# A change to a kernel

A Trainium2 kernel in raw Bass. Each change is traced through the code before it is run; then its result is given, and at the end why.

## The inputs

From the reference program:

~~~python
kernel_name = 'mk_dlrm_tower_d1_rec_r8_2e50d0'
~~~

The reference program's inputs, by name, type and shape:

~~~text
dense_ctx: float32 [2048, 16]
ids: int32 [2048, 27]
tbl_0: float32 [1250, 128]
tbl_1: float32 [12500, 128]
tbl_2: float32 [1000, 128]
tbl_3: float32 [1000, 128]
tbl_4: float32 [1250, 128]
tbl_5: float32 [1250, 128]
tbl_6: float32 [1000, 128]
tbl_7: float32 [1000, 128]
tbl_8: float32 [1000, 128]
tbl_9: float32 [125000, 128]
tbl_10: float32 [12500, 128]
tbl_11: float32 [12500, 128]
tbl_12: float32 [1000, 128]
tbl_13: float32 [12500, 128]
tbl_14: float32 [1250, 128]
tbl_15: float32 [12500, 128]
tbl_16: float32 [1000, 128]
tbl_17: float32 [1250, 128]
tbl_18: float32 [1250, 128]
tbl_19: float32 [1000, 128]
tbl_20: float32 [12500, 128]
tbl_21: float32 [1250, 128]
tbl_22: float32 [1000, 128]
tbl_23: float32 [12500, 128]
tbl_24: float32 [1000, 128]
tbl_25: float32 [12500, 128]
tbl_26: float32 [1000, 128]
W_top1: float32 [367, 512]
b_top1: float32 [512]
W_top2: float32 [512, 256]
b_top2: float32 [256]
W_top3: float32 [256, 1]
~~~

## The kernel

This version passes the check below. Parts that the changes do not touch are left out, as marked.

~~~python
import concourse.bass as bass
from concourse import mybir
from contextlib import ExitStack
P = 128
BATCH, D = 2048, 128
FEATURES = 27
DENSE = 16
ONEHOT = [2, 3, 6, 7, 8, 12, 16, 19, 22, 24, 26]
GATHERED = [f for f in range(FEATURES) if f not in ONEHOT]
NG, NO = len(GATHERED), len(ONEHOT)
NO_FIRST = 7
LATE = ONEHOT[NO_FIRST:]
DMA_RING = 4096
BLK = 256
BLOCKS = BATCH // BLK
TILES = BLK // P
NT = BATCH // P
QUAD = 4
NQ = BLK // QUAD
PAD = P // QUAD
VOCAB = 1000
CHUNKS = 8
VP = VOCAB // CHUNKS
PART = 2
PARTS = CHUNKS // PART
MASK_RING = 5
IDB_RING = 3
GROUP = 4
NGR = NG // GROUP
NGR_FIRST = NGR + len(LATE) // GROUP
SLOTS = GATHERED + ONEHOT
SLOT = FEATURES
RING = 5
def looked_up(b):
    return NO if b > 0 else NO_FIRST
def pairs(b):
    return (looked_up(b) + 1) // 2
def lookup(b, f):
    return f if b == 0 else NO_FIRST + NO * (b - 1) + f
def pair(b, v):
    return v if b == 0 else pairs(0) + pairs(1) * (b - 1) + v
def groups(t):
    return NGR if t >= TILES else NGR_FIRST
def group(t, g):
    return NGR_FIRST * min(t, TILES) + NGR * max(t - TILES, 0) + g
def group_slot(g):
    return GROUP * g if g < NGR else NG + NO_FIRST
UNIT_Q = 8
UNITS = NQ // UNIT_Q
UNITS_TILE = UNITS // TILES
H1, H2 = 512, 256
M1, M2 = H1 // P, H2 // P
MLP_STEPS = M1 + M2 + 1
MLP_FREED = M2 + 1
STRIDE = FEATURES + 1
KMAX = 13
I_CHUNKS = [(0, 9), (9, 18), (18, 26)]
DENSE_HALF = DENSE // 2
DENSE_AT = 9 * KMAX
FAR_AT = 8 * KMAX
BIAS_AT = FAR_AT + 13
K_ROWS = [DENSE_AT + DENSE_HALF, DENSE_AT + DENSE_HALF, BIAS_AT + 1]
PARTS_UNTIL = [6, 12, 18, 24, 29, 34, 39, NO * PARTS]
SPLIT_Z_AT, LAYER1_AT, SPLIT_H1_AT, LAYER2_AT, LAYER3_AT = 3, (3, 4, 5, 6), (5, 7), 7, 0
LATE_LAYER2_AT, LATE_LAYER3_AT = 4, 5
GROUPS_AT = {0: [0], 1: [1], 2: [2], 3: [3, 4]}
FIRST_GROUPS_AT = {1: 0, 2: 1, 3: 2, 5: 3, 6: 4}
def unit_parts(u):
    return [(k // PARTS, k % PARTS) for k in range(PARTS_UNTIL[u - 1] if u > 0 else 0, PARTS_UNTIL[u])]
def build(nc, ids_gather, ids_onehot, dense, tables, w1, b1, w2, b2, w3, y):
    f32, f32r, i32 = mybir.dt.float32, mybir.dt.float32r, mybir.dt.int32
    ALU = mybir.AluOpType
    ACT = mybir.ActivationFunctionType
    dots_dram = nc.dram_tensor("dots_dram", (BLOCKS, P, FEATURES * NQ), f32).ap()
    with ExitStack() as ctx:
        def sb(name, shape, dt):
            return ctx.enter_context(nc.sbuf_tensor(name, shape, dt))
        def pb(name, shape):
            return ctx.enter_context(nc.psum_tensor(name, shape, f32))
        def sem(name):
            return ctx.enter_context(nc.semaphore(name))
# ... lines 82 to 88 left out
        dots = sb("dots", [P, 2, FEATURES * NQ], f32)
        zT = sb("zT", [P, 3, BLK], f32)
        z_hi = sb("z_hi", [P, 3, BLK], f32r)
        z_lo = sb("z_lo", [P, 3, BLK], f32r)
        w1_hi = sb("w1_hi", [P, 3, H1], f32r)
        w1_lo = sb("w1_lo", [P, 3, H1], f32r)
        w2_hi = sb("w2_hi", [P, M1, H2], f32r)
        w2_lo = sb("w2_lo", [P, M1, H2], f32r)
        w3_sb = sb("w3_sb", [P, M2], f32)
        b2_sb = sb("b2_sb", [P, M2], f32)
        h1_hi = sb("h1_hi", [P, M1, BLK], f32r)
        h1_lo = sb("h1_lo", [P, M1, BLK], f32r)
        h2 = sb("h2", [P, M2, BLK], f32)
# ... lines 102 to 104 left out
        STAGES = 6
        staged = [emb[0:VP, 1, k * CHUNKS * D:(k + 1) * CHUNKS * D] for k in range(STAGES)]
        w1_staged = dots[:, 1, 0:3 * H1].rearrange("p (c n) -> p c n", c=3)
        w2_staged = [zT[:, c, :] for c in range(3)] + [h2[:, 0, :]]
        samples = [emb[:, k, :].rearrange("p (b s) -> p b s", s=SLOT) for k in range(2)]
        Y_ROWS, Y_COLS = PAD * (QUAD - 1) + 1, BLK // QUAD
        y_sb = h2[0:Y_ROWS, 0, 0:Y_COLS]
        tile_ps = pb("tile_ps", [P, 2, 512])
        onehot_ps = pb("onehot_ps", [P, 2, 512])
        dots_ps = pb("dots_ps", [P, 2, 512])
        mlp_ps = pb("mlp_ps", [P, 2, 512])
# ... lines 116 to 131 left out
        tile_ps_empty = sem("tile_ps_empty")
        onehot_ps_empty = sem("onehot_ps_empty")
        dots_ps_full = sem("dots_ps_full")
        dots_ps_empty = sem("dots_ps_empty")
        mlp_ps_full = sem("mlp_ps_full")
        mlp_ps_empty = sem("mlp_ps_empty")
        dots_out = [sem(f"dots_out{k}") for k in range(2)]
        last_out = [sem(f"last_out{q}") for q in range(TILES)]
        z_in = [sem(f"z_in{c}") for c in range(3)]
        last_z_in = [sem(f"last_z_in{c}") for c in range(3)]
        dense_in = sem("dense_in")
        z_hi_ready = sem("z_hi_ready")
        z_split = sem("z_split")
# ... lines 145 to 148 left out
        ones_ready = sem("ones_ready")
        h1_hi_ready = sem("h1_hi_ready")
        h1_split = sem("h1_split")
        y_out = sem("y_out")
        block = ctx.enter_context(nc.Block())
        LAST = BLOCKS - 1
        LAST_HALF = FEATURES * NQ // TILES
        def dots_store(b, at, src, ng, s):
            dst = bass.AP(dots_dram.tensor, b * P * FEATURES * NQ + at + s * ng,
                          [[FEATURES * QUAD * ng, PAD], [QUAD * ng, FEATURES], [1, ng]])
            return dst, src[PAD * s:PAD * (s + 1), :].rearrange("p (j g) -> p j g", g=ng)
        def layer1_halves(b):
            if b < LAST:
                return [[mlp_ps[:, k, i * BLK:(i + 1) * BLK] for i in range(2)] for k in range(M1 // 2)]
            return [[ps[:, i, 0:BLK] for i in range(2)] for ps in (mlp_ps, onehot_ps)]
        def layer1_half(b, k):
            if b < LAST:
                return mlp_ps[:, k, :].rearrange("p (m b) -> p m b", m=2)
            return (mlp_ps, onehot_ps)[k][:, :, 0:BLK]
        @block.sync
        def _(sp):
            def load_idb(b, f):
                n = lookup(b, f)
                if n >= IDB_RING:
                    sp.wait_ge(mask_ready, PARTS * (n - IDB_RING + 1))
                sp.dma_start(idb[:, n % IDB_RING, :],
                             ids_onehot[f:f + 1, b * BLK:(b + 1) * BLK].broadcast_to([P, BLK])
                             ).then_inc(idb_in[n % IDB_RING], 16)
            def load_table(f):
                if f >= STAGES:
                    sp.wait_ge(lo_ready, f - STAGES + 1)
                for a, z in ((0, 112), (112, VP)):
                    sp.dma_start(staged[f % STAGES][a:z, :],
                                 tables[ONEHOT[f]].rearrange("(p c) d -> p (c d)", c=CHUNKS)[a:z, :]
                                 ).then_inc(table_in[f], 16)
            def load_weights():
                row = 0
                for c, rows_in in enumerate(K_ROWS[:2] + [BIAS_AT]):
                    sp.dma_start(w1_staged[0:rows_in, c, :], w1[row:row + rows_in, :]).then_inc(w1_in, 16)
                    row += rows_in
                sp.dma_start(w1_staged[BIAS_AT:BIAS_AT + 1, 2, :], b1).then_inc(w1_in, 16)
                for c in range(M1):
                    sp.dma_start(w2_staged[c], w2[c * P:(c + 1) * P, :]).then_inc(weights_in, 16)
                sp.dma_start(w3_sb[:, :], w3).then_inc(weights_in, 16)
                sp.dma_start(b2_sb[:, :], b2).then_inc(weights_in, 16)
            def load_dense(b):
                if b == 0:
                    sp.wait_ge(ones_ready, 1)
                else:
                    sp.wait_ge(z_split, 3 * b)
                sp.dma_start(zT[DENSE_AT:DENSE_AT + DENSE_HALF, 0:2, :],
                             dense[:, b * BLK:(b + 1) * BLK].rearrange("(c p) x -> p c x", c=2)
                             ).then_inc(dense_in, 16)
            def store_dots(b, at, src, ng, landed, samples_of_quad=range(QUAD)):
                for s in samples_of_quad:
                    sp.dma_start(*dots_store(b, at, src, ng, s)).then_inc(landed, 16)
            def load_z(b, at, cols, ng, arrived):
                row, first = QUAD * ng, b * P * FEATURES * NQ + at
                for c, (a, z) in enumerate(I_CHUNKS):
                    src = bass.AP(dots_dram.tensor, first + (STRIDE * a + 1) * row,
                                  [[row, KMAX], [STRIDE * row, z - a], [1, row]])
                    sp.dma_start(zT[0:(z - a) * KMAX, c, cols], src).then_inc(arrived[c], 16)
                src = bass.AP(dots_dram.tensor, first + (KMAX + 1) * row, [[STRIDE * row, 13], [1, row]])
                sp.dma_start(zT[FAR_AT:FAR_AT + 13, 2, cols], src).then_inc(arrived[2], 16)
            def store_y(b):
                sp.wait_ge(mlp_ps_empty, MLP_FREED * (b + 1))
                sp.dma_start(y[0:1, b * BLK:(b + 1) * BLK].rearrange("o (q n) -> (o q) n", q=QUAD),
                             h2[0:Y_ROWS:PAD, 0, 0:Y_COLS]).then_inc(y_out, 16)
            sp.dma_start(idx[:, :], ids_gather).then_inc(idx_in, 16)
            for f in range(IDB_RING):
                load_idb(0, f)
# ... lines 220 to 228 left out
            for b in range(BLOCKS):
                if b > 0:
                    sp.wait_ge(dots_ps_empty, UNITS * b)
                    store_dots(b - 1, 0, dots[:, (b - 1) % 2, :], NQ, dots_out[(b - 1) % 2])
                if b < LAST:
                    load_idb(b + 1, IDB_RING)
                if b > 0:
                    load_dense(b - 1)
                    sp.wait_ge(dots_out[(b - 1) % 2], 16 * QUAD * ((b - 1) // 2 + 1))
                    load_z(b - 1, 0, slice(0, BLK), NQ, z_in)
                if b < LAST:
                    load_idb(b + 1, IDB_RING + 1)
                if 2 <= b < LAST:
# ... lines 242 to 248 left out
            for q in range(TILES):
                sp.wait_ge(dots_ps_empty, UNITS * LAST + UNITS_TILE * (q + 1))
                store_dots(LAST, q * P * LAST_HALF, dots[:, LAST % 2, q * LAST_HALF:(q + 1) * LAST_HALF],
                           NQ // TILES, last_out[q], range(QUAD) if q == 0 else range(QUAD // 2))
                if q == 0:
                    load_dense(LAST)
                sp.wait_ge(last_out[q], 16 * QUAD)
                load_z(LAST, q * P * LAST_HALF, slice(q * P, (q + 1) * P), NQ // TILES,
                       z_in if q == 0 else last_z_in)
                if q == 0:
                    store_y(LAST - 2)
            store_y(LAST - 1)
            sp.wait_ge(y_out, 16 * LAST)
            store_y(LAST)
            sp.wait_ge(y_out, 16 * BLOCKS)
        @block.gpsimd
        def _(pool):
            nc.gpsimd.iota(cmp_i[:, :], pattern=[[1, CHUNKS]], base=0, channel_multiplier=CHUNKS
                           ).then_inc(cmp_iota, 1)
            nc.gpsimd.memset(ident[:, :], 0.0).then_inc(ident_zeroed, 1)
            pool.wait_ge(ident_zeroed, 1)
            nc.gpsimd.affine_select(out=ident[:, :], in_=ident[:, :], compare_op=ALU.not_equal, fill=1.0,
                                    base=0, pattern=[[-1, P]], channel_multiplier=1).then_inc(ident_ready, 1)
            pool.wait_ge(ident_ready, 1)
            pool.wait_ge(idx_in, 16)
            for t in range(NT):
                for g in range(groups(t)):
                    n = group(t, g)
                    if n >= RING:
                        pool.wait_ge(tile_ps_full, n - RING + 1)
                    for i in range(GROUP):
                        feature, at = SLOTS[group_slot(g) + i], GROUP * n + i
                        nc.gpsimd.indirect_dma_start(
                            rows[:, n % RING, i, :], None, tables[feature][:, :],
                            bass.IndirectOffsetOnAxis(idx[:, at:at + 1], 0)
                            ).then_inc(gathered[n % RING], 16)
        @block.scalar
        def _(act):
            def split_hi(f):
                act.wait_ge(table_in[f], 32)
                nc.scalar.copy(tab_hi[0:VP, f, :, :].rearrange("p c d -> p (c d)"), staged[f % STAGES]
                               ).then_inc(hi_ready, 1)
            def empty_onehot(b, v):
                a, z = 2 * v, min(2 * v + 2, looked_up(b))
                act.wait_ge(mask_used, PARTS * lookup(b, z))
                nc.scalar.copy(samples[b % 2][:, :, NG + a:NG + z],
                               onehot_ps[:, pair(b, v) % 2, 0:(z - a) * BLK].rearrange(
                                   "p (k b) -> p b k", k=z - a)
                               ).then_inc(onehot_ps_empty, 1)
            def empty_group(t, g):
                b, q, at = t // TILES, t % TILES, group_slot(g)
                n = group(t, g)
                act.wait_ge(tile_ps_full, n + 1)
                nc.scalar.copy(samples[b % 2][:, q * P:(q + 1) * P, at:at + GROUP],
                               tile_ps[:, n % 2, :].rearrange("p (k b) -> p b k", k=GROUP)
                               ).then_inc(tile_ps_empty, 1)
            def empty_dots(b, u):
                act.wait_ge(dots_ps_full, UNITS * b + u + 1)
                if u == 0 and b == 1:
                    act.wait_ge(w1_lo_ready, 1)
                if u == 0 and b >= 2:
                    act.wait_ge(dots_out[b % 2], 16 * QUAD * (b // 2))
                if b < LAST:
                    dst = dots[:, b % 2, :].rearrange("p (j g) -> p j g", g=NQ)
# ... lines 313 to 317 left out
                nc.scalar.copy(dst[:, :, at:at + UNIT_Q],
                               dots_ps[:, u % 2, 0:UNIT_Q * FEATURES].rearrange("p (c j) -> p j c", c=UNIT_Q)
                               ).then_inc(dots_ps_empty, 1)
            def relu1(b, k):
                act.wait_ge(mlp_ps_full, MLP_STEPS * b + 2 * k + 2)
                nc.scalar.activation(h1_hi[:, 2 * k:2 * k + 2, :], layer1_half(b, k), ACT.Relu
                                     ).then_inc(h1_hi_ready, 1)
            def relu2(b):
                if b > 0:
                    act.wait_ge(y_out, 16 * b)
                for m in range(M2 if b < LAST else M2 - 1):
                    act.wait_ge(mlp_ps_full, MLP_STEPS * b + M1 + m + 1)
                    nc.scalar.activation(h2[:, m, :], mlp_ps[:, m, 0:BLK], ACT.Relu, bias=b2_sb[:, m:m + 1]
                                         ).then_inc(mlp_ps_empty, 1)
            def empty_y(b):
                act.wait_ge(mlp_ps_full, MLP_STEPS * (b + 1))
                nc.scalar.copy(y_sb, mlp_ps[0:Y_ROWS, 0, 0:Y_COLS]).then_inc(mlp_ps_empty, 1)
            def split_w1_hi():
                act.wait_ge(w1_in, 16 * 4)
                for c in range(3):
                    moved = nc.scalar.copy(w1_hi[0:K_ROWS[c], c, :], w1_staged[0:K_ROWS[c], c, :])
                moved.then_inc(w1_hi_ready, 1)
            def split_w2_hi():
                act.wait_ge(weights_in, 16 * (M1 + 2))
                for c in range(M1):
                    moved = nc.scalar.copy(w2_hi[:, c, :], w2_staged[c])
                moved.then_inc(w2_hi_ready, 1)
# ... lines 345 to 354 left out
            for b in range(BLOCKS):
                for u in range(UNITS):
                    t = TILES * b + u // UNITS_TILE + 1
                    for g in GROUPS_AT[u % UNITS_TILE]:
                        if t < NT and g < groups(t):
                            if t == TILES and g == 0:
                                act.wait_ge(lo_ready, NO)
                            empty_group(t, g)
                    empty_dots(b, u)
                    if b < LAST:
                        for f, h in unit_parts(u):
                            if h == PARTS - 1 and (f % 2 == 1 or f == NO - 1):
                                if b == 0 and f == 1:
                                    act.wait_ge(lo_ready, NO)
                                empty_onehot(b + 1, f // 2)
                    if b == 0 and u == 4:
                        split_w1_hi()
                    if b == 0 and u == 5:
                        split_w2_hi()
                    if 1 < b < LAST and u == LAYER3_AT:
                        empty_y(b - 2)
                    if b == LAST and u == LATE_LAYER2_AT:
                        relu2(b - 2)
                    if b == LAST and u == LATE_LAYER3_AT:
                        empty_y(b - 2)
                    if 0 < b < LAST:
# ... lines 381 to 383 left out
                        if u == LAYER2_AT and b < LAST - 1:
                            relu2(b - 1)
            act.wait_ge(dots_ps_empty, UNITS * BLOCKS)
            for s in range(QUAD // 2, QUAD):
                act.dma_start(*dots_store(LAST, (TILES - 1) * P * LAST_HALF, dots[:, LAST % 2, (TILES - 1) * LAST_HALF:],
                                          NQ // TILES, s)).then_inc(last_out[TILES - 1], 16)
            for b in (LAST - 1, LAST):
                for k in range(M1 // 2):
                    relu1(b, k)
                relu2(b)
                empty_y(b)
        @block.vector
        def _(dve):
            def masks(b, f, h):
                k = lookup(b, f)
                if h == 0:
                    dve.wait_ge(idb_in[k % IDB_RING], 16 * (k // IDB_RING + 1))
                n = PARTS * k + h
                if n >= MASK_RING:
                    dve.wait_ge(mask_used, n - MASK_RING + 1)
                for c in range(PART):
                    at = h * PART + c
                    made = nc.vector.tensor_scalar(mask[0:VP, n % MASK_RING, c, :],
                                                   idb[0:VP, k % IDB_RING, :],
                                                   cmp[0:VP, at:at + 1], None, ALU.is_equal)
                made.then_inc(mask_ready, 1)
            def split_lo(f):
                dve.wait_ge(hi_ready, f + 1)
                nc.vector.tensor_tensor(
                    tab_lo[0:VP, f, :, :].rearrange("p c d -> p (c d)"), staged[f % STAGES],
                    tab_hi[0:VP, f, :, :].rearrange("p c d -> p (c d)").bitcast(f32),
                    ALU.subtract).then_inc(lo_ready, 1)
            def split_w1_lo():
                dve.wait_ge(w1_hi_ready, 1)
                for c in range(3):
                    made = nc.vector.tensor_tensor(w1_lo[0:K_ROWS[c], c, :], w1_staged[0:K_ROWS[c], c, :],
                                                   w1_hi[0:K_ROWS[c], c, :].bitcast(f32), ALU.subtract)
                made.then_inc(w1_lo_ready, 1)
            def split_w2_lo():
                dve.wait_ge(w2_hi_ready, 1)
                for c in range(M1):
                    made = nc.vector.tensor_tensor(w2_lo[:, c, :], w2_staged[c],
                                                   w2_hi[:, c, :].bitcast(f32), ALU.subtract)
                made.then_inc(w2_lo_ready, 1)
                dve.wait_ge(w2_lo_ready, 1)
                nc.vector.memset(zT[BIAS_AT // 32 * 32:P, 2, :], 1.0).then_inc(ones_ready, 1)
            def split_z(b, c):
                if c == 0:
                    dve.wait_ge(dense_in, 16 * (b + 1))
                dve.wait_ge(z_in[c], (32 if c == 2 else 16) * (b + 1))
                if b == LAST:
                    dve.wait_ge(last_z_in[c], 32 if c == 2 else 16)
                nc.vector.tensor_copy(z_hi[0:K_ROWS[c], c, :], zT[0:K_ROWS[c], c, :]
                                      ).then_inc(z_hi_ready, 1)
                dve.wait_ge(z_hi_ready, 3 * b + c + 1)
                nc.vector.tensor_tensor(z_lo[0:K_ROWS[c], c, :], zT[0:K_ROWS[c], c, :],
                                        z_hi[0:K_ROWS[c], c, :].bitcast(f32), ALU.subtract
                                        ).then_inc(z_split, 1)
            def split_h1(b, k):
                dve.wait_ge(h1_hi_ready, M1 // 2 * b + k + 1)
                lo, hi = [x[:, 2 * k:2 * k + 2, :] for x in (h1_lo, h1_hi)]
                nc.vector.scalar_tensor_tensor(lo, layer1_half(b, k), 0.0, hi.bitcast(f32), ALU.max,
                                               ALU.subtract).then_inc(h1_split, 1)
            def relu2_half():
                dve.wait_ge(mlp_ps_full, MLP_STEPS * LAST + M1 + M2)
                nc.vector.tensor_scalar(h2[:, 1, :], mlp_ps[:, 1, 0:BLK], b2_sb[:, 1:2], 0.0, ALU.add, ALU.max
                                        ).then_inc(mlp_ps_empty, 1)
            dve.wait_ge(cmp_iota, 1)
            nc.vector.tensor_copy(cmp[:, :], cmp_i[:, :]).then_inc(cmp_ready, 1)
            nc.vector.memset(dots_ps[:, :, :], 0.0).then_inc(dots_ps_zero, 1)
            dve.wait_ge(cmp_ready, 1)
            for f in range(NO_FIRST):
                for h in range(PARTS):
# ... lines 457 to 473 left out
                        split_w1_lo()
                    if b == 0 and u == 5:
                        split_w2_lo()
            for b in (LAST - 1, LAST):
                for c in range(3):
                    split_z(b, c)
                for k in range(M1 // 2):
                    split_h1(b, k)
            relu2_half()
        @block.tensor
        def _(pe):
            def onehot(b, f, h):
                n = pair(b, f // 2)
                if f % 2 == 0 and h == 0 and n >= 2:
                    pe.wait_ge(onehot_ps_empty, n - 1)
                if b == 0 and h == 0:
                    pe.wait_ge(lo_ready, f + 1)
                if b == 1 and h == 0 and f >= NO_FIRST:
                    pe.wait_ge(lo_ready, f + 1)
                out = onehot_ps[:, n % 2, f % 2 * BLK:(f % 2 + 1) * BLK]
                k = PARTS * lookup(b, f) + h
                pe.wait_ge(mask_ready, k + 1)
                for c in range(PART):
                    at = h * PART + c
                    nc.tensor.matmul(out, tab_hi[0:VP, f, at, :], mask[0:VP, k % MASK_RING, c, :],
                                     start=(at == 0), stop=False)
                    done = nc.tensor.matmul(out, tab_lo[0:VP, f, at, :], mask[0:VP, k % MASK_RING, c, :],
                                            start=False, stop=(at == CHUNKS - 1))
                done.then_inc(mask_used, 1)
            def tile_group(t, g):
                n = group(t, g)
                if n >= 2:
                    pe.wait_ge(tile_ps_empty, n - 1)
                pe.wait_ge(gathered[n % RING], 16 * GROUP * (n // RING + 1))
                for i in range(GROUP):
                    done = nc.tensor.transpose(tile_ps[:, n % 2, i * P:(i + 1) * P], rows[:, n % RING, i, :],
                                               ident[:, :])
                done.then_inc(tile_ps_full, 1)
            def dot_unit(b, u):
                n = UNITS * b + u
                if n >= 2:
                    pe.wait_ge(dots_ps_empty, n - 1)
                if u % UNITS_TILE == 0:
                    pe.wait_ge(tile_ps_empty, group(TILES * b + u // UNITS_TILE + 1, 0))
                    pe.wait_ge(onehot_ps_empty, pair(b + 1, 0))
                for i in range(UNIT_Q):
                    for s in range(QUAD):
                        sample = samples[b % 2][:, (u * UNIT_Q + i) * QUAD + s, 0:FEATURES]
                        done = nc.tensor.matmul(
                            dots_ps[PAD * s:PAD * s + FEATURES, u % 2, i * FEATURES:(i + 1) * FEATURES],
                            sample, sample, start=True, stop=True)
                done.then_inc(dots_ps_full, 1)
            def product(out, w_hi, w_lo, x_hi, x_lo, first, last):
                nc.tensor.matmul(out, w_hi, x_hi, start=first, stop=False)
                nc.tensor.matmul(out, w_lo, x_hi, start=False, stop=False)
                return nc.tensor.matmul(out, w_hi, x_lo, start=False, stop=last)
            def layer1(b, m):
                if m == 0 and b > 0:
                    pe.wait_ge(mlp_ps_empty, MLP_FREED * b)
                if m == 0 and b == 0:
                    pe.wait_ge(w1_lo_ready, 1)
                for c in range(3):
                    if m == 0:
                        pe.wait_ge(z_split, 3 * b + c + 1)
                    k, cols = K_ROWS[c], slice(m * P, (m + 1) * P)
                    done = product(layer1_halves(b)[m // 2][m % 2],
                                   w1_hi[0:k, c, cols], w1_lo[0:k, c, cols],
                                   z_hi[0:k, c, :], z_lo[0:k, c, :], c == 0, c == 2)
                done.then_inc(mlp_ps_full, 1)
            def layer2(b):
                if b == 0:
                    pe.wait_ge(w2_lo_ready, 1)
                for m in range(M2):
                    for c in range(M1):
                        if m == 0 and c % 2 == 0:
                            pe.wait_ge(h1_split, M1 // 2 * b + c // 2 + 1)
                        cols = slice(m * P, (m + 1) * P)
                        done = product(mlp_ps[:, m, 0:BLK], w2_hi[:, c, cols], w2_lo[:, c, cols],
                                       h1_hi[:, c, :], h1_lo[:, c, :], c == 0, c == M1 - 1)
                    done.then_inc(mlp_ps_full, 1)
            def layer3(b):
                if b == 0:
                    pe.wait_ge(weights_in, 16 * (M1 + 2))
                pe.wait_ge(mlp_ps_empty, MLP_FREED * b + M2)
                for c in range(M2):
                    for q in range(QUAD):
                        if b < LAST:
                            at = q * NQ // QUAD
                            x = h2[:, c, :].rearrange("p (s g) -> p g s", s=QUAD)[:, at:at + NQ // QUAD, :]
                        else:
                            at = q % 2 * NQ // QUAD
                            x = h2[:, c, q // 2 * P:(q // 2 + 1) * P].rearrange(
                                "p (s g) -> p g s", s=QUAD)[:, at:at + NQ // QUAD, :]
                        done = nc.tensor.matmul(mlp_ps[PAD * q:PAD * q + 1, 0, 0:Y_COLS], w3_sb[:, c:c + 1], x,
                                                start=(c == 0), stop=(c == M2 - 1))
                done.then_inc(mlp_ps_full, 1)
            def last_layers():
                pe.wait_ge(mlp_ps_empty, MLP_FREED * LAST)
                for c in range(3):
                    pe.wait_ge(z_split, 3 * LAST + c + 1)
                    for m in range(M1):
                        k, cols = K_ROWS[c], slice(m * P, (m + 1) * P)
                        done = product(layer1_halves(LAST)[m // 2][m % 2], w1_hi[0:k, c, cols], w1_lo[0:k, c, cols],
                                       z_hi[0:k, c, :], z_lo[0:k, c, :], c == 0, c == 2)
                        if c == 2:
                            done.then_inc(mlp_ps_full, 1)
                for c in range(M1):
                    if c % 2 == 0:
                        pe.wait_ge(h1_split, M1 // 2 * LAST + c // 2 + 1)
                    for m in range(M2):
                        cols = slice(m * P, (m + 1) * P)
                        done = product(mlp_ps[:, m, 0:BLK], w2_hi[:, c, cols], w2_lo[:, c, cols],
                                       h1_hi[:, c, :], h1_lo[:, c, :], c == 0, c == M1 - 1)
                        if c == M1 - 1:
                            done.then_inc(mlp_ps_full, 1)
            pe.wait_ge(ident_ready, 1)
            for f in range(NO_FIRST):
                for h in range(PARTS):
                    onehot(0, f, h)
                if f in FIRST_GROUPS_AT:
                    tile_group(0, FIRST_GROUPS_AT[f])
            pe.wait_ge(dots_ps_zero, 1)
            for b in range(BLOCKS):
                for u in range(UNITS):
# ... lines 598 to 616 left out
            for m in range(M1):
                layer1(LAST - 1, m)
            layer2(LAST - 1)
            layer3(LAST - 1)
            last_layers()
            layer3(LAST)
def pair_column(a, c):
    i, j = min(a, c), max(a, c)
    return j * (j - 1) // 2 + i
def layer1_rows():
    pairs = FEATURES * (FEATURES - 1) // 2
    def pair(row):
        return pair_column(SLOTS[row // FEATURES], SLOTS[row % FEATURES])
    order = []
    for c, (a, z) in enumerate(I_CHUNKS):
        order += [pair(STRIDE * i + k) for k in range(1, KMAX + 1) for i in range(a, z)]
        if c < 2:
            order += [pairs + c * DENSE_HALF + i for i in range(DENSE_HALF)]
    order += [pair(STRIDE * i + KMAX + 1) for i in range(13)]
    return order
def kernel(**inputs):
# ... lines 638 to 644 left out
    dense = _np.asarray(inputs["dense_ctx"])
# ... lines 646 to 663 left out
    aps = {k: nc.dram_tensor(k, v.shape, _mybir.dt.from_np(v.dtype), kind="ExternalInput").ap()
           for k, v in arrays.items()}
    y = nc.dram_tensor("y", (1, BATCH), _mybir.dt.float32, kind="ExternalOutput").ap()
# ... lines 667 to 671 left out
~~~

## The check

Each version is built for the chip and then run in the instruction-level simulator with its race detector on. The run must end, and the outputs must be finite and agree with the reference within bounds. A version can fail by a data race, a semaphore race, a deadlock, NaN or inf, wrong values, a read of memory that it has not written, or a refusal by the build. The simulator fills memory that was never written with NaN and refuses most reads of bytes that still belong to an earlier tile.

## Change 1, to the kernel above

~~~diff
--- before.py
+++ after.py
@@ -62,7 +62,8 @@
 K_ROWS = [DENSE_AT + DENSE_HALF, DENSE_AT + DENSE_HALF, BIAS_AT + 1]
 PARTS_UNTIL = [6, 12, 18, 24, 29, 34, 39, NO * PARTS]
 SPLIT_Z_AT, LAYER1_AT, SPLIT_H1_AT, LAYER2_AT, LAYER3_AT = 3, (3, 4, 5, 6), (5, 7), 7, 0
-LATE_LAYER2_AT, LATE_LAYER3_AT = 4, 5
+LATE_LAYER2_AT, LATE_LAYER3_AT = 2, 3
+LOAD_Z_AT = 1
 GROUPS_AT = {0: [0], 1: [1], 2: [2], 3: [3, 4]}
 FIRST_GROUPS_AT = {1: 0, 2: 1, 3: 2, 5: 3, 6: 4}
 def unit_parts(u):
@@ -108,7 +109,6 @@
         w2_staged = [zT[:, c, :] for c in range(3)] + [h2[:, 0, :]]
         samples = [emb[:, k, :].rearrange("p (b s) -> p b s", s=SLOT) for k in range(2)]
         Y_ROWS, Y_COLS = PAD * (QUAD - 1) + 1, BLK // QUAD
-        y_sb = h2[0:Y_ROWS, 0, 0:Y_COLS]
         tile_ps = pb("tile_ps", [P, 2, 512])
         onehot_ps = pb("onehot_ps", [P, 2, 512])
         dots_ps = pb("dots_ps", [P, 2, 512])
@@ -138,6 +138,8 @@
         dots_out = [sem(f"dots_out{k}") for k in range(2)]
         last_out = [sem(f"last_out{q}") for q in range(TILES)]
         z_in = [sem(f"z_in{c}") for c in range(3)]
+        late_z_in = [sem(f"late_z_in{c}") for c in range(3)]
+        late_dense_in = sem("late_dense_in")
         last_z_in = [sem(f"last_z_in{c}") for c in range(3)]
         dense_in = sem("dense_in")
         z_hi_ready = sem("z_hi_ready")
@@ -149,6 +151,7 @@
         ones_ready = sem("ones_ready")
         h1_hi_ready = sem("h1_hi_ready")
         h1_split = sem("h1_split")
+        relu2_half_done = sem("relu2_half_done")
         y_out = sem("y_out")
         block = ctx.enter_context(nc.Block())
         LAST = BLOCKS - 1
@@ -157,14 +160,26 @@
             dst = bass.AP(dots_dram.tensor, b * P * FEATURES * NQ + at + s * ng,
                           [[FEATURES * QUAD * ng, PAD], [QUAD * ng, FEATURES], [1, ng]])
             return dst, src[PAD * s:PAD * (s + 1), :].rearrange("p (j g) -> p j g", g=ng)
-        def layer1_halves(b):
-            if b < LAST:
-                return [[mlp_ps[:, k, i * BLK:(i + 1) * BLK] for i in range(2)] for k in range(M1 // 2)]
-            return [[ps[:, i, 0:BLK] for i in range(2)] for ps in (mlp_ps, onehot_ps)]
-        def layer1_half(b, k):
-            if b < LAST:
-                return mlp_ps[:, k, :].rearrange("p (m b) -> p m b", m=2)
-            return (mlp_ps, onehot_ps)[k][:, :, 0:BLK]
+        def z_loads(b, at, cols, ng):
+            row, first = QUAD * ng, b * P * FEATURES * NQ + at
+            for c, (a, z) in enumerate(I_CHUNKS):
+                yield c, zT[0:(z - a) * KMAX, c, cols], bass.AP(
+                    dots_dram.tensor, first + (STRIDE * a + 1) * row,
+                    [[row, KMAX], [STRIDE * row, z - a], [1, row]])
+            yield 2, zT[FAR_AT:FAR_AT + 13, 2, cols], bass.AP(
+                dots_dram.tensor, first + (KMAX + 1) * row, [[STRIDE * row, 13], [1, row]])
+        def z_loads_tile(q):
+            return z_loads(LAST, q * P * LAST_HALF, slice(q * P, (q + 1) * P), NQ // TILES)
+        def dense_load(b):
+            return (zT[DENSE_AT:DENSE_AT + DENSE_HALF, 0:2, :],
+                    dense[:, b * BLK:(b + 1) * BLK].rearrange("(c p) x -> p c x", c=2))
+        last_quarters = [ps[:, i, 0:BLK] for ps in (tile_ps, onehot_ps) for i in range(2)]
+        def y_ps(b):
+            return dots_ps if b == LAST - 1 else mlp_ps
+        def hidden2(b):
+            return h2 if b < LAST else zT
+        def y_at(b):
+            return h2[0:Y_ROWS, 0, 0:Y_COLS] if b < LAST else zT[0:Y_ROWS, 2, 0:Y_COLS]
         @block.sync
         def _(sp):
             def load_idb(b, f):
@@ -196,24 +211,15 @@
                     sp.wait_ge(ones_ready, 1)
                 else:
                     sp.wait_ge(z_split, 3 * b)
-                sp.dma_start(zT[DENSE_AT:DENSE_AT + DENSE_HALF, 0:2, :],
-                             dense[:, b * BLK:(b + 1) * BLK].rearrange("(c p) x -> p c x", c=2)
-                             ).then_inc(dense_in, 16)
+                sp.dma_start(*dense_load(b)).then_inc(dense_in, 16)
             def store_dots(b, at, src, ng, landed, samples_of_quad=range(QUAD)):
                 for s in samples_of_quad:
                     sp.dma_start(*dots_store(b, at, src, ng, s)).then_inc(landed, 16)
-            def load_z(b, at, cols, ng, arrived):
-                row, first = QUAD * ng, b * P * FEATURES * NQ + at
-                for c, (a, z) in enumerate(I_CHUNKS):
-                    src = bass.AP(dots_dram.tensor, first + (STRIDE * a + 1) * row,
-                                  [[row, KMAX], [STRIDE * row, z - a], [1, row]])
-                    sp.dma_start(zT[0:(z - a) * KMAX, c, cols], src).then_inc(arrived[c], 16)
-                src = bass.AP(dots_dram.tensor, first + (KMAX + 1) * row, [[STRIDE * row, 13], [1, row]])
-                sp.dma_start(zT[FAR_AT:FAR_AT + 13, 2, cols], src).then_inc(arrived[2], 16)
             def store_y(b):
-                sp.wait_ge(mlp_ps_empty, MLP_FREED * (b + 1))
+                sp.wait_ge(mlp_ps_empty, MLP_FREED * (b + 1) if b < LAST else MLP_FREED * (b + 1) - 1)
                 sp.dma_start(y[0:1, b * BLK:(b + 1) * BLK].rearrange("o (q n) -> (o q) n", q=QUAD),
-                             h2[0:Y_ROWS:PAD, 0, 0:Y_COLS]).then_inc(y_out, 16)
+                             h2[0:Y_ROWS:PAD, 0, 0:Y_COLS] if b < LAST else zT[0:Y_ROWS:PAD, 2, 0:Y_COLS]
+                             ).then_inc(y_out, 16)
             sp.dma_start(idx[:, :], ids_gather).then_inc(idx_in, 16)
             for f in range(IDB_RING):
                 load_idb(0, f)
@@ -229,13 +235,13 @@
             for b in range(BLOCKS):
                 if b > 0:
                     sp.wait_ge(dots_ps_empty, UNITS * b)
-                    store_dots(b - 1, 0, dots[:, (b - 1) % 2, :], NQ, dots_out[(b - 1) % 2])
+                    store_dots(b - 1, 0, dots[:, (b - 1) % 2, :], NQ, dots_out[(b - 1) % 2], range(QUAD // 2))
                 if b < LAST:
                     load_idb(b + 1, IDB_RING)
                 if b > 0:
+                    store_dots(b - 1, 0, dots[:, (b - 1) % 2, :], NQ, dots_out[(b - 1) % 2],
+                               range(QUAD // 2, QUAD))
                     load_dense(b - 1)
-                    sp.wait_ge(dots_out[(b - 1) % 2], 16 * QUAD * ((b - 1) // 2 + 1))
-                    load_z(b - 1, 0, slice(0, BLK), NQ, z_in)
                 if b < LAST:
                     load_idb(b + 1, IDB_RING + 1)
                 if 2 <= b < LAST:
@@ -251,12 +257,11 @@
                 store_dots(LAST, q * P * LAST_HALF, dots[:, LAST % 2, q * LAST_HALF:(q + 1) * LAST_HALF],
                            NQ // TILES, last_out[q], range(QUAD) if q == 0 else range(QUAD // 2))
                 if q == 0:
-                    load_dense(LAST)
-                sp.wait_ge(last_out[q], 16 * QUAD)
-                load_z(LAST, q * P * LAST_HALF, slice(q * P, (q + 1) * P), NQ // TILES,
-                       z_in if q == 0 else last_z_in)
-                if q == 0:
                     store_y(LAST - 2)
+            sp.wait_ge(last_out[TILES - 1], 16 * QUAD)
+            for c, dst, src in z_loads_tile(TILES - 1):
+                if c < 2:
+                    sp.dma_start(dst, src).then_inc(last_z_in[c], 16)
             store_y(LAST - 1)
             sp.wait_ge(y_out, 16 * LAST)
             store_y(LAST)
@@ -282,6 +287,19 @@
                             rows[:, n % RING, i, :], None, tables[feature][:, :],
                             bass.IndirectOffsetOnAxis(idx[:, at:at + 1], 0)
                             ).then_inc(gathered[n % RING], 16)
+            pool.wait_ge(z_split, 3 * (LAST - 1))
+            pool.wait_ge(dots_out[(LAST - 1) % 2], 16 * QUAD * ((LAST - 1) // 2 + 1))
+            for c, dst, src in z_loads(LAST - 1, 0, slice(0, BLK), NQ):
+                nc.gpsimd.dma_start(dst, src).then_inc(late_z_in[c], 16)
+            pool.wait_ge(z_split, 3 * LAST)
+            nc.gpsimd.dma_start(*dense_load(LAST)).then_inc(late_dense_in, 16)
+            pool.wait_ge(last_out[0], 16 * QUAD)
+            for c, dst, src in z_loads_tile(0):
+                nc.gpsimd.dma_start(dst, src).then_inc(late_z_in[c], 16)
+            pool.wait_ge(last_out[TILES - 1], 16 * QUAD)
+            for c, dst, src in z_loads_tile(TILES - 1):
+                if c == 2:
+                    nc.gpsimd.dma_start(dst, src).then_inc(last_z_in[c], 16)
         @block.scalar
         def _(act):
             def split_hi(f):
@@ -318,20 +336,31 @@
                 nc.scalar.copy(dst[:, :, at:at + UNIT_Q],
                                dots_ps[:, u % 2, 0:UNIT_Q * FEATURES].rearrange("p (c j) -> p j c", c=UNIT_Q)
                                ).then_inc(dots_ps_empty, 1)
+            def load_z(b):
+                if b == 0:
+                    act.wait_ge(ones_ready, 1)
+                else:
+                    act.wait_ge(z_split, 3 * b)
+                act.wait_ge(dots_out[b % 2], 16 * QUAD * (b // 2 + 1))
+                for c, dst, src in z_loads(b, 0, slice(0, BLK), NQ):
+                    act.dma_start(dst, src).then_inc(z_in[c], 16)
             def relu1(b, k):
                 act.wait_ge(mlp_ps_full, MLP_STEPS * b + 2 * k + 2)
-                nc.scalar.activation(h1_hi[:, 2 * k:2 * k + 2, :], layer1_half(b, k), ACT.Relu
-                                     ).then_inc(h1_hi_ready, 1)
+                nc.scalar.activation(h1_hi[:, 2 * k:2 * k + 2, :].rearrange("p m b -> p (m b)"),
+                                     mlp_ps[:, k, :], ACT.Relu).then_inc(h1_hi_ready, 1)
+            def relu1_quarter(m):
+                act.wait_ge(mlp_ps_full, MLP_STEPS * LAST + m)
+                nc.scalar.activation(h1_hi[:, m, :], last_quarters[m], ACT.Relu).then_inc(h1_hi_ready, 1)
             def relu2(b):
-                if b > 0:
+                if 0 < b < LAST:
                     act.wait_ge(y_out, 16 * b)
                 for m in range(M2 if b < LAST else M2 - 1):
                     act.wait_ge(mlp_ps_full, MLP_STEPS * b + M1 + m + 1)
-                    nc.scalar.activation(h2[:, m, :], mlp_ps[:, m, 0:BLK], ACT.Relu, bias=b2_sb[:, m:m + 1]
+                    nc.scalar.activation(hidden2(b)[:, m, :], mlp_ps[:, m, 0:BLK], ACT.Relu, bias=b2_sb[:, m:m + 1]
                                          ).then_inc(mlp_ps_empty, 1)
             def empty_y(b):
-                act.wait_ge(mlp_ps_full, MLP_STEPS * (b + 1))
-                nc.scalar.copy(y_sb, mlp_ps[0:Y_ROWS, 0, 0:Y_COLS]).then_inc(mlp_ps_empty, 1)
+                act.wait_ge(mlp_ps_full, MLP_STEPS * (b + 1) + (M1 if b == LAST - 1 else 0))
+                nc.scalar.copy(y_at(b), y_ps(b)[0:Y_ROWS, 0, 0:Y_COLS]).then_inc(mlp_ps_empty, 1)
             def split_w1_hi():
                 act.wait_ge(w1_in, 16 * 4)
                 for c in range(3):
@@ -371,6 +400,8 @@
                         split_w1_hi()
                     if b == 0 and u == 5:
                         split_w2_hi()
+                    if 0 < b < LAST and u == LOAD_Z_AT:
+                        load_z(b - 1)
                     if 1 < b < LAST and u == LAYER3_AT:
                         empty_y(b - 2)
                     if b == LAST and u == LATE_LAYER2_AT:
@@ -387,11 +418,14 @@
             for s in range(QUAD // 2, QUAD):
                 act.dma_start(*dots_store(LAST, (TILES - 1) * P * LAST_HALF, dots[:, LAST % 2, (TILES - 1) * LAST_HALF:],
                                           NQ // TILES, s)).then_inc(last_out[TILES - 1], 16)
-            for b in (LAST - 1, LAST):
-                for k in range(M1 // 2):
-                    relu1(b, k)
-                relu2(b)
-                empty_y(b)
+            for k in range(M1 // 2):
+                relu1(LAST - 1, k)
+            relu2(LAST - 1)
+            for m in range(M1):
+                relu1_quarter(m)
+            empty_y(LAST - 1)
+            relu2(LAST)
+            empty_y(LAST)
         @block.vector
         def _(dve):
             def masks(b, f, h):
@@ -430,24 +464,41 @@
             def split_z(b, c):
                 if c == 0:
                     dve.wait_ge(dense_in, 16 * (b + 1))
-                dve.wait_ge(z_in[c], (32 if c == 2 else 16) * (b + 1))
-                if b == LAST:
-                    dve.wait_ge(last_z_in[c], 32 if c == 2 else 16)
+                if b < LAST - 1:
+                    dve.wait_ge(z_in[c], (32 if c == 2 else 16) * (b + 1))
+                else:
+                    dve.wait_ge(late_z_in[c], 32 if c == 2 else 16)
                 nc.vector.tensor_copy(z_hi[0:K_ROWS[c], c, :], zT[0:K_ROWS[c], c, :]
                                       ).then_inc(z_hi_ready, 1)
                 dve.wait_ge(z_hi_ready, 3 * b + c + 1)
                 nc.vector.tensor_tensor(z_lo[0:K_ROWS[c], c, :], zT[0:K_ROWS[c], c, :],
                                         z_hi[0:K_ROWS[c], c, :].bitcast(f32), ALU.subtract
                                         ).then_inc(z_split, 1)
+            def split_z_tile(q, c):
+                if q == 0:
+                    if c == 0:
+                        dve.wait_ge(late_dense_in, 16)
+                    dve.wait_ge(late_z_in[c], (32 if c == 2 else 16) * 2)
+                else:
+                    dve.wait_ge(last_z_in[c], 32 if c == 2 else 16)
+                k, cols = K_ROWS[c], slice(q * P, (q + 1) * P)
+                nc.vector.tensor_copy(z_hi[0:k, c, cols], zT[0:k, c, cols]).then_inc(z_hi_ready, 1)
+                dve.wait_ge(z_hi_ready, 3 * (LAST + q) + c + 1)
+                nc.vector.tensor_tensor(z_lo[0:k, c, cols], zT[0:k, c, cols], z_hi[0:k, c, cols].bitcast(f32),
+                                        ALU.subtract).then_inc(z_split, 1)
             def split_h1(b, k):
                 dve.wait_ge(h1_hi_ready, M1 // 2 * b + k + 1)
-                lo, hi = [x[:, 2 * k:2 * k + 2, :] for x in (h1_lo, h1_hi)]
-                nc.vector.scalar_tensor_tensor(lo, layer1_half(b, k), 0.0, hi.bitcast(f32), ALU.max,
+                lo, hi = [x[:, 2 * k:2 * k + 2, :].rearrange("p m b -> p (m b)") for x in (h1_lo, h1_hi)]
+                nc.vector.scalar_tensor_tensor(lo, mlp_ps[:, k, :], 0.0, hi.bitcast(f32), ALU.max,
                                                ALU.subtract).then_inc(h1_split, 1)
+            def split_h1_quarter(m):
+                dve.wait_ge(h1_hi_ready, M1 // 2 * LAST + m + 1)
+                nc.vector.scalar_tensor_tensor(h1_lo[:, m, :], last_quarters[m], 0.0, h1_hi[:, m, :].bitcast(f32),
+                                               ALU.max, ALU.subtract).then_inc(h1_split, 1)
             def relu2_half():
                 dve.wait_ge(mlp_ps_full, MLP_STEPS * LAST + M1 + M2)
-                nc.vector.tensor_scalar(h2[:, 1, :], mlp_ps[:, 1, 0:BLK], b2_sb[:, 1:2], 0.0, ALU.add, ALU.max
-                                        ).then_inc(mlp_ps_empty, 1)
+                nc.vector.tensor_scalar(hidden2(LAST)[:, 1, :], mlp_ps[:, 1, 0:BLK], b2_sb[:, 1:2], 0.0, ALU.add,
+                                        ALU.max).then_inc(relu2_half_done, 1)
             dve.wait_ge(cmp_iota, 1)
             nc.vector.tensor_copy(cmp[:, :], cmp_i[:, :]).then_inc(cmp_ready, 1)
             nc.vector.memset(dots_ps[:, :, :], 0.0).then_inc(dots_ps_zero, 1)
@@ -474,11 +525,15 @@
                         split_w1_lo()
                     if b == 0 and u == 5:
                         split_w2_lo()
-            for b in (LAST - 1, LAST):
+            for c in range(3):
+                split_z(LAST - 1, c)
+            for k in range(M1 // 2):
+                split_h1(LAST - 1, k)
+            for q in range(TILES):
                 for c in range(3):
-                    split_z(b, c)
-                for k in range(M1 // 2):
-                    split_h1(b, k)
+                    split_z_tile(q, c)
+            for m in range(M1):
+                split_h1_quarter(m)
             relu2_half()
         @block.tensor
         def _(pe):
@@ -536,7 +591,7 @@
                     if m == 0:
                         pe.wait_ge(z_split, 3 * b + c + 1)
                     k, cols = K_ROWS[c], slice(m * P, (m + 1) * P)
-                    done = product(layer1_halves(b)[m // 2][m % 2],
+                    done = product(mlp_ps[:, m // 2, m % 2 * BLK:(m % 2 + 1) * BLK],
                                    w1_hi[0:k, c, cols], w1_lo[0:k, c, cols],
                                    z_hi[0:k, c, :], z_lo[0:k, c, :], c == 0, c == 2)
                 done.then_inc(mlp_ps_full, 1)
@@ -554,32 +609,37 @@
             def layer3(b):
                 if b == 0:
                     pe.wait_ge(weights_in, 16 * (M1 + 2))
-                pe.wait_ge(mlp_ps_empty, MLP_FREED * b + M2)
+                pe.wait_ge(mlp_ps_empty, MLP_FREED * b + (M2 if b < LAST else M2 - 1))
+                if b == LAST:
+                    pe.wait_ge(relu2_half_done, 1)
+                if b == LAST - 1:
+                    pe.wait_ge(dots_ps_empty, UNITS * BLOCKS)
                 for c in range(M2):
                     for q in range(QUAD):
                         if b < LAST:
                             at = q * NQ // QUAD
-                            x = h2[:, c, :].rearrange("p (s g) -> p g s", s=QUAD)[:, at:at + NQ // QUAD, :]
+                            x = hidden2(b)[:, c, 0:BLK].rearrange("p (s g) -> p g s", s=QUAD)[:, at:at + NQ // QUAD, :]
                         else:
                             at = q % 2 * NQ // QUAD
-                            x = h2[:, c, q // 2 * P:(q // 2 + 1) * P].rearrange(
+                            x = hidden2(b)[:, c, q // 2 * P:(q // 2 + 1) * P].rearrange(
                                 "p (s g) -> p g s", s=QUAD)[:, at:at + NQ // QUAD, :]
-                        done = nc.tensor.matmul(mlp_ps[PAD * q:PAD * q + 1, 0, 0:Y_COLS], w3_sb[:, c:c + 1], x,
+                        done = nc.tensor.matmul(y_ps(b)[PAD * q:PAD * q + 1, 0, 0:Y_COLS], w3_sb[:, c:c + 1], x,
                                                 start=(c == 0), stop=(c == M2 - 1))
                 done.then_inc(mlp_ps_full, 1)
-            def last_layers():
-                pe.wait_ge(mlp_ps_empty, MLP_FREED * LAST)
+            def last_layer1():
+                pe.wait_ge(tile_ps_empty, group(NT, 0))
                 for c in range(3):
-                    pe.wait_ge(z_split, 3 * LAST + c + 1)
+                    pe.wait_ge(z_split, 3 * (LAST + TILES - 1) + c + 1)
                     for m in range(M1):
                         k, cols = K_ROWS[c], slice(m * P, (m + 1) * P)
-                        done = product(layer1_halves(LAST)[m // 2][m % 2], w1_hi[0:k, c, cols], w1_lo[0:k, c, cols],
+                        done = product(last_quarters[m], w1_hi[0:k, c, cols], w1_lo[0:k, c, cols],
                                        z_hi[0:k, c, :], z_lo[0:k, c, :], c == 0, c == 2)
                         if c == 2:
                             done.then_inc(mlp_ps_full, 1)
+            def last_layer2():
+                pe.wait_ge(mlp_ps_empty, MLP_FREED * (LAST - 1) + M2)
                 for c in range(M1):
-                    if c % 2 == 0:
-                        pe.wait_ge(h1_split, M1 // 2 * LAST + c // 2 + 1)
+                    pe.wait_ge(h1_split, M1 // 2 * LAST + c + 1)
                     for m in range(M2):
                         cols = slice(m * P, (m + 1) * P)
                         done = product(mlp_ps[:, m, 0:BLK], w2_hi[:, c, cols], w2_lo[:, c, cols],
@@ -617,8 +677,9 @@
             for m in range(M1):
                 layer1(LAST - 1, m)
             layer2(LAST - 1)
+            last_layer1()
             layer3(LAST - 1)
-            last_layers()
+            last_layer2()
             layer3(LAST)
 def pair_column(a, c):
     i, j = min(a, c), max(a, c)
~~~

### Trace

1. Hunks in order.
- LATE_LAYER2_AT and LATE_LAYER3_AT become 2 and 3; LOAD_Z_AT = 1 is new; `y_sb` goes.
- New semaphores are `late_z_in[3]`, `late_dense_in` and `relu2_half_done`.
- Helpers: `z_loads`, `dense_load`, `last_quarters` (banks of tile_ps and onehot_ps), `y_ps` (dots_ps for block 6), and `hidden2` and `y_at` (zT for block 7).
- sync: dots stores are split in halves around an idb load. `load_z` and `load_dense(LAST)` leave this queue. Tile 1 loads for c < 2 stay, after `last_out[1]`.
- gpsimd: z loads of block 6, dense of block 7, tile 0 loads, tile 1 load for c == 2.
- scalar: `load_z(b-1)` at unit 1; quarters for layer 1 of block 7; a new tail.
- vector: `split_z_tile`, `split_h1_quarter`, and relu2_half into zT.
- tensor: last_layer1 moves before layer3(6); last_layer2 follows it.
Partly left out: kernel, the unit loop of the tensor queue, the unit loop of the vector queue, and sync lines 242 to 248.

2. Split stores and `load_z` on scalar: can they deadlock? In block b, sync stores half, then `load_idb(b + 1, IDB_RING)` waits mask_ready 4*(n-2) with n = 7 + 11b + 3. That means all four masks of (b+1, 0). They belong to unit 0 (`PARTS_UNTIL[0]` = 6). Scalar blocks only at unit 1, after its copies of dots units 0 and 1 and of onehot pair 0, so the masks of unit 0 do not need what scalar withholds. `load_dense(b-1)` comes after the second half store and so cannot hold it back. No cycle shows in the printed lines.

3. `load_z(b)` for b = 0..5. It waits z_split 3b (ones_ready for 0) and dots_out[b%2] 64*(b//2+1). For b = 0: 64, the four stores of block 0. For b = 4: 192, blocks 0, 2 and 4. The store of block b+2 on the same semaphore needs `empty_dots(b+2, …)`, later on this same scalar queue, so the wait cannot be met by other increments. z_in of block b+1 is issued after z_split 3(b+1), past the vector wait. The bytes w2_staged keeps in zT are released by `w2_lo_ready`, which precedes ones_ready. Closed.

4. Block 6 on gpsimd: z_split 18, dots_out[0] >= 64*4 = 256 (blocks 0, 2, 4, 6). It then loads full columns 0:256 of zT rows 0..116, incrementing `late_z_in`. Vector's `split_z(6, c)` waits dense_in 112 and late_z_in 16/16/32. The dense writes of blocks 0..6 sum to 112. These agree.

5. Block 7 on gpsimd: `pool.wait_ge(z_split, 3 * LAST)` = 21 precedes the dense load, the tile 0 loads and the c == 2 load of tile 1. Hence each write there follows the reads of split_z(6). The late_z_in count of 32/32/64 is correct, and the second batch starts only after the first wait was passed.

6. Tile 1, c = 0 and 1, on sync. The code is `sp.wait_ge(last_out[TILES - 1], 16 * QUAD)` and then `sp.dma_start(dst, src).then_inc(last_z_in[c], 16)`, with dst = zT[0:117, c, 128:256]. Are those bytes free? Their earlier users are gpsimd's block 6 load and the vector reads in split_z(6), both finished only at z_split 20 for c = 1. The removed `load_dense(LAST)` carried `sp.wait_ge(z_split, 3 * b)` = 21 on this queue, and nothing replaces it directly.

7. Can another wait on sync imply z_split 21? List for sync at block 7 and after:
- `load_dense(6)` waits z_split 18.
- dots_ps_empty 56, 60 and 64 come from scalar copies of dots; they need dot_unit on tensor, which waits for tile_ps_empty, onehot_ps_empty and dots_ps_empty.
- `store_y(5)` waits mlp_ps_empty 18, which is empty_y(5) on scalar at unit 3 of block 7.
- last_out[1] = 64 has two sync stores and two scalar stores, the latter after `act.wait_ge(dots_ps_empty, UNITS * BLOCKS)`.
Scalar's work before them is relu2(5), empty_y(5) and the copies.

8. Could the left-out loops supply it? z_split 19..21 is made by `split_z(LAST - 1, c)`, printed after vector's unit loop. Its first consumer on tensor, `layer1(LAST - 1, m)`, is printed after tensor's loop, behind all dot units. Scalar's relu1(6, 0) comes after the scalar stores to last_out[1]. Sync lines 242 to 248 stand under `2 <= b < LAST` or close by before the final store loop; a wait there for 21 would sit before the dots stores of block 7. The old code placed that wait in load_dense(LAST) inside the q loop. No printed link connects split_z(6) to `last_out[1]`.

9. Concretely: tensor finishes dot units 56..63, scalar copies them, the stores land, and sync starts writing zT[0:117, 0, 128:256]. Meanwhile gpsimd may still be loading block 6's zT, or vector may still be in `tensor_copy(z_hi…)` / `tensor_tensor(z_lo…)` of block 6. Issue order gives nothing here; the Trainium skill page on DMA says nothing orders DMAs except waiting on a completion semaphore. Both a write-after-read and a write-after-write are unordered. In time block 6 will usually be ahead, so values may well be right, but the race detector judges order by semaphores.

10. Remaining places: mlp_ps_full. Through block 5 it is 42, layer1(6) 46, layer2(6) 48, last_layer1 49..52, layer3(6) 53, last_layer2 54 and 55, layer3(7) 56. Waits: relu1_quarter 49+m, empty_y(6) 49+4 = 53, relu2(7) 54, relu2_half 55, empty_y(7) 56. All match.

11. mlp_ps_empty: 18, relu2(6) 20, empty_y(6) 21, relu2(7) 22, empty_y(7) 23. last_layer2 waits 20, layer3(7) 22 plus relu2_half_done, store_y(7) 23. All from scalar. Matches.

12. z_hi overwrite by split_z_tile(0, c): vector first passes split_h1(6, 1), whose relu1 waits 42+4 = 46, all of layer1(6). Quarter writes of h1_hi wait 49, after layer2(6) in tensor order; matmuls complete in program order per the Trainium skill on TensorE. PSUM banks: quarters sit in four separate banks, emptied (`group(NT, 0)`, and onehot_ps_empty pair(8, 0) through dot_unit). dots_ps for y(6) waits dots_ps_empty 64. zT as hidden layer is written after z_split 27 was consumed. No fault there.

13. Weighing: counts and new banks hold; the dropped z_split wait on sync is the one gap, and no printed chain restores it. It needs no particular timing for a happens-before detector. The forecast is a data race on zT between the tile 1 loads on sync and block 6's load and split. The residual doubt is a hidden wait or a detector that judges by actual overlap.

Verdict before the run: it fails with a data race (chance of passing: 13 in 100).

### Result

The version failed with a data race.

~~~text
RaceCondition: Single-core race (core 0)
WRITE(zT) without proper synchronization with prior op READ(zT) which is DVE instruction #743, but this WRITE is only synchronized with DVE instructions through #741. The current op is SDMA packets on HWDGE queue of SP (qSPDynamicHW) engines 0,1,2,3,4,5,6,7,8,9,10,11,12 (#164 on engine 0).
Prior Instruction I-2965 : DVE TensorTensor wait:S[z_hi_ready]>=19 out=[dt.float32r@z_lo_set:[[768, 125], [1, 256]]] in=[dt.float32@zT_set:[[768, 125], [1, 256]], dt.float32@z_hi_set:[[768, 125], [1, 256]]] op=AluOpType.subtract  update:S[z_split]++1
Current Instruction I-325 :  SP DMACopy wait:S[last_out1]>=64 out=[dt.float32@zT_set+128:[[768, 117], [1, 1], [1, 128]]] in=[dt.float32@dots_dram_set+1659008:[[128, 13], [3584, 9], [1, 128]]] queue=qSPDynamicHW mode=Copy oob_is_err=True cce_op=AluOpType.bypass single_packet=False ant_dge_precooked=False  update:S[last_z_in0]+=16
~~~

## Trying a fix

Steps 6 to 9 found it: DVE #743, the subtract waiting `z_hi_ready` >= 19, is block 6's chunk 0 and yields `z_split` 19. SP's `last_z_in0` load knows DVE only through #741. A `z_split` wait of 21 on SP covers both its chunks.

~~~diff
--- before.py
+++ after.py
@@ -259,4 +259,5 @@
                 if q == 0:
                     store_y(LAST - 2)
+            sp.wait_ge(z_split, 3 * LAST)
             sp.wait_ge(last_out[TILES - 1], 16 * QUAD)
             for c, dst, src in z_loads_tile(TILES - 1):
~~~

With `z_split` at 21 every read of `split_z(LAST - 1, c)` is over, and so are the loads it awaited through `late_z_in`. No cycle appears: `load_dense(6)` is already issued, and block 6's loads on gpsimd need only earlier stores and splits. Tile 0 and the dense rows are disjoint from the bytes written here. The remaining risk is a second fault that this race hid, in the new tail or in left-out lines; the printed counts hold, so a pass is likely. Chance of passing: 87 in 100.

The patched version passed the check.

The run confirms the wait on SP under the simulator; the patched version was not run on a chip. It cures the fault. The `z_split` count of 21 also holds both loads for chunk 2's split, which they do not need; waits of 19 and 20 inside the loop would be narrower and were not run. The forecast's "need only earlier stores and splits" omits the gathers ahead on gpsimd's queue, which wait on `tile_ps_full`. That no cycle appears rests in part on the left-out lines of the unit loops; that the run ended bears it out.

## Why change 1 failed

Engines synchronize only through semaphores, by the Trainium skill's page "Trainium Architecture — The Big Picture": a write to bytes that another engine reads first needs a wait that implies that this read is done. Before the change `load_dense(LAST)` carried `sp.wait_ge(z_split, 3 * b)` on sync, ahead of every block 7 load of `zT`.

On a chip the same order is missing, and block 6 could be split from block 7's values. Whether the timing ever permits it is not run.

The trace in hindsight. The forecast of a data race was right, by the right cause; steps 6 to 9 decided it. Recounting the z_split, mlp_ps_full, mlp_ps_empty and late_z_in values gives the trace's numbers.

Step 8 leaned on left-out loops; the message settles that no hidden wait supplied the order, and that the detector judges by synchronization. The write-after-write with gpsimd's block 6 load in step 9 is not named by the message; the added wait covers it as well, since each split had waited for `late_z_in`. Step 9 states the DMA rule too widely: within one ring, a later packet's write does come after an earlier packet's read. That does not order the accesses at fault here, a read by vector and a write from another queue. The patched version, with only that wait added, supports the closings in steps 2 to 5 and 10 to 12 under the simulator.

To carry over. When a load moves to another queue and takes its wait with it, list the instructions left on the old queue that relied on that wait, and find for each an order that still implies that the earlier accesses it must follow are done.
